# A change to a kernel

A Trainium2 kernel in raw Bass. Each change is traced through the code before it is run; then its result is given, and at the end why.

## The inputs

From the reference program:

~~~python
kernel_name = 'mk_conv_seq_d4_conv_nchw512_r4_7381de'
~~~

The reference program's inputs, by name, type and shape:

~~~text
x: float32 [16, 128, 16, 16]
L0_conv_w1: float32 [16, 256]
L0_conv_b1: float32 [16]
L0_conv_w2: float32 [128, 16]
L0_conv_b2: float32 [128]
L1_conv_reduce_w: float32 [64, 128]
L1_conv_reduce_b: float32 [64]
L1_conv_dw_w: float32 [64, 1, 3, 3]
L1_conv_dw_b: float32 [64]
L1_conv_bn_gamma: float32 [64]
L1_conv_bn_beta: float32 [64]
L1_conv_bn_mean: float32 [64]
L1_conv_bn_var: float32 [64]
L1_conv_gate_w1: float32 [8, 64]
L1_conv_gate_b1: float32 [8]
L1_conv_gate_w2: float32 [64, 8]
L1_conv_gate_b2: float32 [64]
L1_conv_temperature: float32 [8, 1, 1]
L1_conv_post_w: float32 [128, 128]
L1_conv_post_b: float32 [128]
L2_conv_gamma: float32 [128]
L2_conv_beta: float32 [128]
L2_conv_w_qkv: float32 [384, 128]
L2_conv_b_qkv: float32 [384]
L2_conv_w_proj: float32 [128, 128]
L2_conv_b_proj: float32 [128]
L3_conv_Wq: float32 [128, 128, 3, 3]
L3_conv_Wk: float32 [128, 128, 3, 3]
L3_conv_Wv: float32 [128, 128, 3, 3]
L3_conv_Wc: float32 [128, 128, 3, 3]
L3_conv_gamma: float32 [128]
L3_conv_beta: float32 [128]
~~~

## The kernel

This version passes the check below. Parts that the changes do not touch are left out, as marked.

~~~python
from contextlib import ExitStack
import numpy as np
import concourse.bass as bass
from concourse import mybir
N, C, H, W = 16, 128, 16, 16
HW = H * W
PAIRS = N // 2
PX = 2 * HW
P = 128
CH = HW // P
HID0 = 2 * C // 16
MID = C // 2
HID1 = MID // 8
HEADS = 8
DH = C // HEADS
SLOT = 32
QUADS = HEADS * SLOT // P
TAPS = 9
PW = W + 2
GC = C // 32
GPX = P // N
BATCH = 4
BATCHES = HW // GPX // BATCH
L2_SCALE = DH ** -0.5
L3_SCALE = float(1.0 / np.sqrt(np.float32(C)))
FAR = -1e30
STAGE = {1: 0, 3: 1, 4: 2, 5: 3, 6: 4, 7: 5, 9: 6, 10: 7, 11: 8, 13: 9, 14: 10, 15: 11, 16: 12, 17: 13, 18: 14,
         20: 15, 21: 16}
STAGES = 17
SLOTS = 3 * HEADS
TAPS_IN = [0, 0, 0, 1, 2, 2, 2, 2, 3, 1, 1, 1, 1, 1, 1, 0, 3, 1, 1, 1, 1, 1, 1, 0]
CONV_OUT = {7: 0, 14: 1, 22: 2}
LAG = 2
OUT_SLOT = 2 * HEADS + LAG
F32 = mybir.dt.float32
F32R = mybir.dt.float32r
ALU = mybir.AluOpType
ACT = mybir.ActivationFunctionType
X = mybir.AxisListType.X
SMALL = [("ident", P), ("lo_rows", 1), ("hi_rows", 1), ("one_row", 1), ("sign_b", 1),
         ("w1x", HID0), ("w1o", HID0), ("w2", C), ("b1", 1), ("b2", 1),
         ("reduce_w", MID), ("reduce_b", 1), ("dw", TAPS), ("dw_b", 1), ("bn_gamma", 1), ("bn_beta", 1),
         ("bn_mean", 1), ("bn_var", 1), ("gb1", 1), ("gb2", 1), ("bq", QUADS), ("bv", 1), ("bproj", 1),
         ("wproj", C),
         ("gw1", 2 * HID1), ("gw2", P), ("fwd", CH * 2 * P), ("mask1", P), ("mask3", P), ("group", P),
         ("mean_all", P), ("inv_aa", HW), ("inv_bb", HW), ("inv_ab", HW), ("even_a", HW), ("even_b", HW),
         ("temp", 1), ("post1", C), ("post2", C), ("post_b", 1), ("combine", 2 * SLOT),
         ("gn_gamma", 1), ("gn_beta", 1), ("wq", QUADS * P), ("wk", QUADS * P),
         ("bk", QUADS), ("wv", C), ("ln_gamma", 1), ("ln_beta", 1)]
AT, _o = {}, 0
for _n, _w in SMALL:
    AT[_n] = (_o, _o + _w)
    _o += _w
SMALL_W = _o
FIRST_W = AT["gw1"][0]
def program(nc, x, small, convs, out):
    with ExitStack() as ctx:
        def sb(name, shape, dt=F32):
            return ctx.enter_context(nc.sbuf_tensor(name, shape, dt))
        def sem(name):
            return ctx.enter_context(nc.semaphore(name))
        cst = sb("cst", [P, SMALL_W])
        def c(name, rows=P, r0=0):
            a, b = AT[name]
            return cst[r0:r0 + rows, a:b]
        w_stage = sb("w_stage", [P, TAPS * C])
        w_hi = sb("w_hi", [P, 3, TAPS, C], F32R)
        w_lo = sb("w_lo", [P, 3, TAPS, C], F32R)
        neg_b2 = sb("neg_b2", [P, 1])
        neg_gb2 = sb("neg_gb2", [P, 1])
        bn_scale = sb("bn_scale", [P, 1])
        bn_shift = sb("bn_shift", [P, 1])
        bn_tmp = sb("bn_tmp", [P, 2])
        bq_lo = sb("bq_lo", [P, QUADS])
        proj_bias = sb("proj_bias", [P, 1])
# ... lines 76 to 165 left out
        w3 = qk[:, :, :, :].rearrange("p s q x -> p (s q x)")
        w3_hi, w3_lo = w3[:, 0:TAPS * C], w3[:, TAPS * C:2 * TAPS * C]
        virt = qkv3[0]
        act3 = qkv3[1]
# ... lines 170 to 179 left out
        bank = [ctx.enter_context(nc.psum_tensor(f"bank{n}", [P, 512], F32)) for n in range(8)]
        FRONT = (0, 1)
        S_BANK = 2
        ST_BANK = (3, 4)
        O_BANK = (5, 6)
        H_BANK = (S_BANK, FRONT[1])
        CONV = 7
        def s_bank(n):
            if n < HEADS:
                return O_BANK[n % 2]
            return O_BANK[1] if n < HEADS + HEADS // 2 + LAG and n % 2 else S_BANK
        def s_before(n):
            return max([k + 1 for k in range(n) if s_bank(k) == s_bank(n)], default=0)
# ... lines 193 to 199 left out
        o0_done, o0_scaled, diff0_done, sum_x_done = sem("o0_done"), sem("o0_scaled"), sem("diff0_done"), sem("sum_x_done")
        hid0_done, hid0_relu, z0_done, z0_exp = sem("hid0_done"), sem("hid0_relu"), sem("z0_done"), sem("z0_exp")
        z0_chain, x1_done = sem("z0_chain"), sem("x1_done")
        red_done, red_copied, dw_tap, xr_done, n2_done = sem("red_done"), sem("red_copied"), sem("dw_tap"), sem("xr_done"), sem("n2_done")
        n2m_done, rn_done, xh_done = sem("n2m_done"), sem("rn_done"), sem("xh_done")
        hid1_done, hid1_relu, z1_done, z1_exp, z1_chain = sem("hid1_done"), sem("hid1_relu"), sem("z1_done"), sem("z1_exp"), sem("z1_chain")
        xht_done, xht_copied, dft_done, ab_copied = sem("xht_done"), sem("xht_copied"), sem("dft_done"), sem("ab_copied")
        b_signed_done, squares_done = sem("b_signed_done"), sem("squares_done")
        dot1_done, even_done, filt_done = sem("dot1_done"), sem("even_done"), sem("filt_done")
        logit1_done, nmax1_done, att1_exp, att1_chain = sem("logit1_done"), sem("nmax1_done"), sem("att1_exp"), sem("att1_chain")
        even_copied, filt_scaled, patt_done, patt_copied = sem("even_copied"), sem("filt_scaled"), sem("patt_done"), sem("patt_copied")
        y1_done, x2_done = sem("y1_done"), sem("x2_done")
        gn_chain, gsum_done, gvar_done, grstd_done, xn_done = sem("gn_chain"), sem("gsum_done"), sem("gvar_done"), sem("grstd_done"), sem("xn_done")
        qk_done, v_done, qk_high, qk_low, v_copied = sem("qk_done"), sem("v_done"), sem("qk_high"), sem("qk_low"), sem("v_copied")
        k_rows, v_high, p_split = sem("k_rows"), sem("v_high"), sem("p_split")
        s_done, s_max, maxt_done, maxt_copied = sem("s_done"), sem("s_max"), sem("maxt_done"), sem("maxt_copied")
        st_done, st_exp, pv_done, den_done, h_scaled = sem("st_done"), sem("st_exp"), sem("pv_done"), sem("den_done"), sem("h_scaled")
        o2_copied, ot_done, x2_res_done = sem("o2_copied"), sem("ot_done"), sem("x2_res_done")
        ht_done, ht_copied, proj_done, x3_done = sem("ht_done"), sem("ht_copied"), sem("proj_done"), sem("x3_done")
        x3_kept = sem("x3_kept")
        pad_hi_done, pad_lo_done, conv_done, conv_copied = sem("pad_hi_done"), sem("pad_lo_done"), sem("conv_done"), sem("conv_copied")
        dot3_done, v3t_done, logit3_done, nmax3_done = sem("dot3_done"), sem("v3t_done"), sem("logit3_done"), sem("nmax3_done")
        att3_exp, att3_inv_done, att3_scaled, att3t_done = sem("att3_exp"), sem("att3_inv_done"), sem("att3_scaled"), sem("att3t_done")
        att3t_copied, v3t_copied, virt_done, virt_copied = sem("att3t_copied"), sem("v3t_copied"), sem("virt_done"), sem("virt_copied")
        ln_chain, tot3_done, var3_done, rstd3_done, ln_ready = sem("ln_chain"), sem("tot3_done"), sem("var3_done"), sem("rstd3_done"), sem("ln_ready")
        act3_done, last_hi, last_lo, last_conv = sem("act3_done"), sem("last_hi"), sem("last_lo"), sem("last_conv")
        y_done, y_stored = sem("y_done"), sem("y_stored")
        def tiled(t):
            return t[:, :].rearrange("p (t n x) -> p n t x", n=N, x=GPX)
        def halves(t):
            return t[:, :, :].rearrange("p m (e k) -> p m e k", e=2)
        def after(eng, s, value):
            if not (isinstance(value, int) and value <= 0):
                eng.wait_ge(s, value)
        x_d = x.rearrange("n c h w -> c n (h w)")
        out_d = out.rearrange("n c h w -> c n (h w)")
        block = ctx.enter_context(nc.Block())
        @block.sync
        def _(sp):
            sp.dma_start(x_in[:, :, :], x_d[:, 0:2, :]).then_inc(x_loaded, 16)
            sp.dma_start(cst[:, 0:FIRST_W], small[:, 0:FIRST_W]).then_inc(cst_loaded, 16)
            sp.dma_start(cst[:, FIRST_W:], small[:, FIRST_W:]).then_inc(cst2_loaded, 16)
            for k in range(4):
                if k:
                    sp.wait_ge(w_split, k)
                sp.dma_start(w_stage[:, :], convs[:, k * TAPS * C:(k + 1) * TAPS * C]).then_inc(wst_loaded, 16)
            with sp.Fori(1, PAIRS) as i:
                sp.wait_ge(xt_done, i)
                sp.wait_ge(o0_done, i)
                sp.wait_ge(sum_x_done, i)
                sp.wait_ge(diff0_done, i)
                sp.dma_start(x_in[:, :, :], x_d[:, bass.ds(2 * i, 2), :]).then_inc(x_loaded, 16)
            with sp.Fori(0, PAIRS) as i:
                sp.wait_ge(y_done, i + 1)
                sp.dma_start(out_d[:, bass.ds(2 * i, 2), :], y[:, bass.ds(i * PX, PX)]
                             .rearrange("p (m x) -> p m x", m=2)).then_inc(y_stored, 16)
            sp.wait_ge(y_stored, 16 * PAIRS)
        @block.gpsimd
        def _(pool):
            pool.memset(pow_half[:, :], -0.5).then_inc(pool_set, 1)
            pool.memset(red[:, :, :], 0.0).then_inc(pool_set, 1)
            pool.memset(pads[:, :, :, :, :].bitcast(F32), 0.0).then_inc(pool_set, 1)
            pool.memset(nmax2[:, :, :, :, :], 0.0).then_inc(pool_set, 1)
            pool.memset(v_t[:, :, :, :, :].bitcast(F32), 0.0).then_inc(pool_set, 1)
            pool.wait_ge(vec_pre, 1)
            pool.wait_ge(pool_set, 1)
            pool.tensor_tensor(bn_tmp[:, 1:2], bn_tmp[:, 0:1], pow_half[:, 0:1], ALU.pow).then_inc(bn_pow, 1)
            def split_weights(k, hi, lo):
                pool.wait_ge(wst_loaded, 16 * (k + 1))
                pool.tensor_copy(hi, w_stage[:, :]).then_inc(w_split_hi, 1)
                pool.wait_ge(w_split_hi, k + 1)
                pool.tensor_tensor(lo, w_stage[:, :], hi.bitcast(F32), ALU.subtract).then_inc(w_split, 1)
            def parts(k):
                return [t[:, k, :, :].rearrange("p t c -> p (t c)") for t in (w_hi, w_lo)]
            def stage(k, i):
                if k == 3:
                    pool.wait_ge(o0_scaled, 2 * i + 2)
                    pool.wait_ge(x_loaded, 16 * i + 16)
                    pool.tensor_tensor(diff0[:, :, :], x_in[:, :, :], o0[:, :, :], ALU.subtract).then_inc(diff0_done, 1)
                if k == 8:
                    pool.wait_ge(n2m_done, i + 1)
                    pool.tensor_tensor(rn[:, :], n2m[:, :], pow_half[:, 0:1], ALU.pow).then_inc(rn_done, 1)
                if k == 11:
                    pool.wait_ge(ab_copied, i + 1)
                    pool.tensor_tensor(b_signed[:, :], ab[:, 1, :], c("sign_b").to_broadcast([P, P]),
                                       ALU.mult).then_inc(b_signed_done, 1)
                    pool.tensor_tensor(ab_sq[:, :, :], ab[:, :, :], ab[:, :, :], ALU.mult).then_inc(squares_done, 1)
                    pool.tensor_tensor(a_times_b[:, :], ab[:, 0, :], ab[:, 1, :], ALU.mult).then_inc(squares_done, 1)
                if k == 16:
                    pool.wait_ge(gvar_done, i + 1)
                    pool.tensor_tensor(grstd[:, :], gvar[:, :], pow_half[:, 0:2], ALU.pow).then_inc(grstd_done, 1)
            def residual(i):
                pool.wait_ge(x2_done, 2 * i + 2)
                after(pool, x3_done, 2 * i)
                pool.tensor_tensor(x2_res[:, :, :].rearrange("p m x -> p (m x)"),
                                   x2[:, :, :].rearrange("p m x -> p (m x)"),
                                   proj_bias[:, :].to_broadcast([P, PX]), ALU.add).then_inc(x2_res_done, 1)
            def keep(j):
                pool.wait_ge(pad_hi_done, 2 * j + 2)
                pool.tensor_copy(x3[:, bass.ds(j * PX, PX)],
                                 x3_pair[:, :, :].rearrange("p m x -> p (m x)")).then_inc(x3_kept, 1)
            def prob_low(j, n):
                pool.wait_ge(st_exp, 2 * HEADS * j + n + 1)
                if n >= 3:
                    pool.wait_ge(pv_done, 2 * HEADS * j + n - 2)
                pool.tensor_tensor(p_lo[:, n % 3, :, :], prob[:, n % 2, :, :], p_hi[:, n % 3, :, :].bitcast(F32),
                                   ALU.subtract).then_inc(p_split, 1)
            def slots(j, i=None, cj=None):
                before = not (isinstance(j, int) and j == 0)
                residual(j)
                for s in range(SLOTS):
                    if s == 3 and before:
                        keep(j - 1)
                    if s in (0, 4) and cj is None:
                        split_weights(1 + s // 4, *parts(1 + s // 4))
                    if s >= HEADS:
                        prob_low(j, s - HEADS)
                    if s in STAGE and i is not None:
                        stage(STAGE[s], i)
            pool.wait_ge(pool_set, 5)
# ... lines 320 to 326 left out
            slots(0, 1)
            with pool.Fori(2, PAIRS) as i:
                slots(i - 1, i, i - 2)
            slots(PAIRS - 1, None, PAIRS - 2)
            keep(PAIRS - 1)
            pool.wait_ge(pv_done, 2 * HEADS * PAIRS)
            pool.memset(v_flat.bitcast(F32), 0.0).then_inc(pool_set, 1)
            split_weights(3, w3_hi, w3_lo)
# ... lines 335 to 337 left out
        def _(act):
            def conv_copy(i, w):
                act.wait_ge(conv_done, 3 * i + w + 1)
                act.activation(tiled(qkv3[w])[:, bass.ds(2 * i, 2), :, :],
                               bank[CONV][:, :].rearrange("p (m t x) -> p m t x", m=2, x=GPX),
                               ACT.Copy).then_inc(conv_copied, 1)
            def stage(k, i):
                if k == 1:
                    act.wait_ge(e_min_done, i + 1)
                    for m in range(2):
                        act.activation(att0[:, m, :], bank[1][:, m * C:(m + 1) * C], ACT.Exp, bias=e_min[:, m:m + 1],
                                       scale=-1.0, accum_out=att0_sum[:, m:m + 1]).then_inc(att0_exp, 1)
                if k == 2:
                    act.wait_ge(att0t_done, i + 1)
                    act.activation(att0_t[:, :, :], bank[0][:, 0:2 * C], ACT.Copy).then_inc(att0t_copied, 1)
                if k == 3:
                    act.wait_ge(o0_done, i + 1)
                    act.wait_ge(att0_inv_done, i + 1)
                    after(act, x1_done, 2 * i)
                    for m in range(2):
                        act.activation(o0[:, m, :], bank[1][:, m * HW:(m + 1) * HW], ACT.Identity,
                                       scale=att0_inv[:, m:m + 1], accum_out=sum_o0[:, m:m + 1]).then_inc(o0_scaled, 1)
                if k == 4:
                    act.wait_ge(hid0_done, i + 1)
                    act.activation(hid0[:, :], bank[0][0:HID0, 0:2], ACT.Relu, bias=c("b1", HID0),
                                   scale=1.0 / HW).then_inc(hid0_relu, 1)
                if k == 5:
                    act.wait_ge(z0_done, i + 1)
                    act.activation(z0[:, :], bank[1][:, 0:2], ACT.Exp, bias=neg_b2[:, :], scale=-1.0).then_inc(z0_exp, 1)
                if k == 6:
                    act.wait_ge(red_done, i + 1)
                    act.activation(red[:, 1:H + 1, 1:W + 1], bank[0][:, 0:HW].rearrange("p (h w) -> p h w", w=W),
                                   ACT.Identity, bias=c("reduce_b")).then_inc(red_copied, 1)
                if k == 8:
                    act.wait_ge(dw_tap, TAPS * i + TAPS)
                    act.activation(xr[:, :], even[:, :], ACT.Relu, bias=bn_shift[:, :],
                                   scale=bn_scale[:, :], accum_out=sum_xr[:, :]).then_inc(xr_done, 1)
                    act.wait_ge(xr_done, i + 1)
                    act.activation(sq_junk[:, :], xr[:, :], ACT.Square, accum_out=n2[:, :]).then_inc(n2_done, 1)
                if k == 9:
                    act.wait_ge(hid1_done, i + 1)
                    act.activation(hid1[:, :], bank[1][0:2 * HID1, 0:1], ACT.Relu, bias=c("gb1", 2 * HID1),
                                   scale=1.0 / HW).then_inc(hid1_relu, 1)
                if k == 10:
                    act.wait_ge(z1_done, i + 1)
                    act.activation(z1[:, :], bank[0][:, 0:1], ACT.Exp, bias=neg_gb2[:, :], scale=-1.0).then_inc(z1_exp, 1)
                if k == 11:
                    act.wait_ge(dft_done, i + 1)
                    act.activation(ab[:, :, :], bank[0][:, 0:2 * P], ACT.Copy).then_inc(ab_copied, 1)
                if k == 12:
                    act.wait_ge(even_done, i + 1)
                    act.activation(even[:, :], bank[0][:, 0:HW], ACT.Copy).then_inc(even_copied, 1)
                    act.wait_ge(nmax1_done, i + 1)
                    act.activation(att1[:, :], logit1[:, :], ACT.Exp, bias=nmax1[:, :],
                                   accum_out=att1_sum[:, :]).then_inc(att1_exp, 1)
                if k == 13:
                    act.wait_ge(filt_done, i + 1)
                    act.wait_ge(z1_chain, 3 * i + 3)
                    act.activation(filt[:, :], bank[1][:, 0:HW], ACT.Identity, scale=fscale[:, :]).then_inc(filt_scaled, 1)
            def o2_copy(j, m, half):
                act.wait_ge(pv_done, 2 * HEADS * j + HEADS * m + HEADS // 2 * (half + 1))
                after(act, ot_done, 2 * j + m)
                act.activation(o2[:, QUADS * half:QUADS * (half + 1), :].rearrange("p q x -> p (q x)"),
                               bank[O_BANK[half]][:, :], ACT.Copy).then_inc(o2_copied, 1)
            def h_copy(j, m):
                act.wait_ge(ht_done, 2 * j + m + 1)
                act.activation(h_c[:, m, :], bank[H_BANK[m]][:, 0:HW], ACT.Copy).then_inc(ht_copied, 1)
            def qk_high_parts(i, what):
                for q in range(QUADS):
                    if what == "q":
                        act.wait_ge(qk_done, 4 * i + q + 1)
                        act.activation(q_hm[:, q, :], bank[FRONT[q]][:, :], ACT.Identity, bias=bq_lo[:, q:q + 1],
                                       scale=c("lo_rows")).then_inc(qk_high, 1)
                    else:
                        act.wait_ge(qk_done, 4 * i + QUADS + q + 1)
                        act.activation(k_hi[:, q, :], bank[ST_BANK[q]][:, :], ACT.Identity,
                                       bias=c("bk")[:, q:q + 1]).then_inc(qk_high, 1)
            def slots(j, i=None, cj=None):
                for s in range(SLOTS):
                    n = s - HEADS
                    if s == 1 and not (isinstance(j, int) and j == 0):
                        h_copy(j - 1, 1)
                    if n >= 0:
                        scores = bank[ST_BANK[n % 2]][:, :]
                        act.wait_ge(st_done, 2 * HEADS * j + n + 1)
                        if n >= 3:
                            act.wait_ge(pv_done, 2 * HEADS * j + n - 2)
                        act.activation(p_hi[:, n % 3, :, :], scores, ACT.Exp, scale=L2_SCALE)
                        if n >= 2:
                            act.wait_ge(p_split, 2 * HEADS * j + n - 1)
                        act.activation(prob[:, n % 2, :, :], scores, ACT.Exp, scale=L2_SCALE).then_inc(st_exp, 1)
                    if n == HEADS // 2 + LAG - 1 or n == HEADS + HEADS // 2 + LAG - 1:
                        o2_copy(j, n // HEADS, 0)
                    if n == HEADS + LAG - 1:
                        o2_copy(j, 0, 1)
                    if s == OUT_SLOT + 1:
                        h_copy(j, 0)
                    if s in CONV_OUT and cj is not None:
                        conv_copy(cj, CONV_OUT[s])
                    if s in STAGE and i is not None:
                        stage(STAGE[s], i)
                if i is not None:
                    qk_high_parts(i, "q")
                o2_copy(j, 1, 1)
                if i is not None:
                    qk_high_parts(i, "k")
            act.wait_ge(vec_set, 5)
            act.wait_ge(cst_loaded, 16)
            act.wait_ge(pool_set, 7)
            for k in range(STAGES):
                stage(k, 0)
            qk_high_parts(0, "q")
            qk_high_parts(0, "k")
            slots(0, 1)
            with act.Fori(2, PAIRS) as i:
                slots(i - 1, i, i - 2)
            slots(PAIRS - 1, None, PAIRS - 2)
            h_copy(PAIRS - 1, 1)
            for w in range(3):
                conv_copy(PAIRS - 1, w)
            for b in range(BATCHES + 1):
                if b < BATCHES:
                    act.wait_ge(nmax3_done, b + 1)
                    if b >= 2:
                        act.wait_ge(att3_scaled, b - 1)
                    for g in range(BATCH):
                        act.activation(att3[b % 2][:, g * P:(g + 1) * P], logit3[b % 2][:, g * P:(g + 1) * P], ACT.Exp,
                                       bias=nmax3[:, b % 2, g:g + 1],
                                       accum_out=att3_sum[:, b % 2, g:g + 1]).then_inc(att3_exp, 1)
                    act.wait_ge(v3t_done, b + 1)
                    if b >= 2:
                        act.wait_ge(virt_done, b - 1)
                    act.activation(v3_t[:, b % 2, :, :], bank[2 + b % 2][:, :], ACT.Copy).then_inc(v3t_copied, 1)
                if b >= 1:
                    act.wait_ge(att3t_done, b)
                    act.activation(att3_t[(b - 1) % 2], bank[4 + (b - 1) % 2][:, :], ACT.Copy).then_inc(att3t_copied, 1)
            act.wait_ge(ln_ready, 1)
            with act.Fori(0, N) as n:
                act.activation(act3[:, bass.ds(n * HW, HW)].rearrange("p (t x) -> p t x", x=GPX),
                               tiled(virt)[:, bass.ds(n, 1), :, :], ACT.Relu, bias=lb[:, bass.ds(n, 1)],
                               scale=la[:, bass.ds(n, 1)]).then_inc(act3_done, 1)
        @block.vector
        def _(dve):
            dve.memset(ones_r[:, :].bitcast(F32), 1.0).then_inc(vec_set, 1)
            dve.wait_ge(cst_loaded, 16)
            dve.tensor_scalar(bn_tmp[:, 0:1], c("bn_var"), 1e-5, None, ALU.add).then_inc(vec_pre, 1)
            dve.tensor_scalar(neg_b2[:, :], c("b2"), -1.0, None, ALU.mult).then_inc(vec_set, 1)
            dve.tensor_scalar(neg_gb2[:, :], c("gb2"), -1.0, None, ALU.mult).then_inc(vec_set, 1)
            dve.tensor_scalar(bq_lo[:, :], c("bq"), c("lo_rows"), None, ALU.mult).then_inc(vec_set, 1)
            dve.tensor_tensor(bn_shift[:, :], c("dw_b"), c("bn_mean"), ALU.subtract).then_inc(vec_pre, 1)
            dve.wait_ge(bn_pow, 1)
            dve.tensor_tensor(bn_scale[:, :], bn_tmp[:, 1:2], c("bn_gamma"), ALU.mult).then_inc(vec_pre, 1)
            dve.wait_ge(vec_pre, 3)
            dve.scalar_tensor_tensor(bn_shift[:, :], bn_shift[:, :], bn_scale[:, :], c("bn_beta"),
                                     ALU.mult, ALU.add).then_inc(vec_set, 1)
            dve.wait_ge(bias_mm, 1)
            dve.tensor_tensor(proj_bias[:, :], bank[CONV][:, 0:1], c("bproj"), ALU.add).then_inc(vec_set, 1)
            dve.wait_ge(vec_set, 6)
            dve.wait_ge(pool_set, 7)
            def stage(k, i):
                if k == 0:
# ... lines 499 to 519 left out
                if k in (6, 7, 8):
                    dve.wait_ge(red_copied, i + 1)
                    for t in range(3 * (k - 6), 3 * (k - 5)):
                        tap = red[:, t // 3:t // 3 + H, t % 3:t % 3 + W]
                        wt = c("dw")[:, t:t + 1]
                        if t == 0:
                            dve.tensor_scalar(dwa, tap, wt, None, ALU.mult).then_inc(dw_tap, 1)
                        else:
                            dve.wait_ge(dw_tap, TAPS * i + t)
                            dve.scalar_tensor_tensor(dwa, tap, wt, dwa, ALU.mult,
                                                     ALU.add).then_inc(dw_tap, 1)
# ... lines 531 to 547 left out
                if k == 12:
                    if isinstance(i, int) and i == 0:
                        dve.wait_ge(cst2_loaded, 16)
                    dve.wait_ge(dot1_done, i + 1)
# ... lines 552 to 598 left out
            def qk_low_parts(i, what):
                for q in range(QUADS):
                    if what == "q":
                        dve.wait_ge(qk_high, 4 * i + q + 1)
                        dve.scalar_tensor_tensor(q_hl[:, q, :], bank[FRONT[q]][:, :], c("bq")[:, q:q + 1],
                                                 q_hm[:, q, :].bitcast(F32), ALU.add, ALU.subtract).then_inc(qk_low, 1)
                    else:
                        dve.wait_ge(qk_high, 4 * i + QUADS + q + 1)
                        dve.scalar_tensor_tensor(k_lo[:, q, :], bank[ST_BANK[q]][:, :], c("bk")[:, q:q + 1],
                                                 k_hi[:, q, :].bitcast(F32), ALU.add, ALU.subtract).then_inc(qk_low, 1)
            def values(i):
                dve.wait_ge(v_done, i + 1)
                for m in range(2):
                    v = bank[S_BANK][:, m * HW:(m + 1) * HW].rearrange("p (n a d) -> p n a d", a=2, d=DH)
                    v_m = v_t[:, m, :, :, :].rearrange("p k t (a e z) -> p (k t) a e z", a=3, e=2)
                    v_h, v_l = [v_m[:, :, 0:3:2, e, 0:DH] for e in range(2)]
                    dve.tensor_copy(v_h, v).then_inc(v_high, 1)
                    dve.wait_ge(v_high, 2 * i + m + 1)
                    dve.tensor_tensor(v_l, v, v_h.bitcast(F32), ALU.subtract).then_inc(v_copied, 1)
                for q in range(QUADS):
                    dve.wait_ge(qk_low, 4 * i + QUADS + q + 1)
                    dve.tensor_scalar(k_lo[:, q, :], k_lo[:, q, :].bitcast(F32), c("hi_rows"), c("one_row"),
                                      ALU.mult, ALU.add).then_inc(k_rows, 1)
            def join_max(j, m):
                dve.wait_ge(maxt_done, 2 * j + m + 1)
                if m:
                    dve.wait_ge(st_done, 2 * HEADS * j + HEADS)
                dve.scalar_tensor_tensor(q_max[:, :, :], q_hl[:, :, m * HW:(m + 1) * HW].bitcast(F32), c("hi_rows"),
                                         bank[ST_BANK[1]][:, :].rearrange("p (q x) -> p q x", q=QUADS),
                                         ALU.mult, ALU.add).then_inc(maxt_copied, 1)
            def row_max(j, n):
                m, h = n // HEADS, n % HEADS
                dve.wait_ge(s_done, 2 * HEADS * j + n + 1)
                col = SLOT * (h % 4) + DH
                dve.tensor_reduce(nmax2[:, m, :, h // 4, col:col + 1],
                                  bank[s_bank(n)][:, :].rearrange("p (k s) -> p k s", k=CH), X, ALU.max,
                                  negate=True).then_inc(s_max, 1)
            def normalise(j, m):
                out_h = bank[S_BANK][:, :].rearrange("p (n w) -> p n w", w=SLOT)
                dve.wait_ge(ot_done, 2 * j + m + 1)
                dve.reciprocal(den2[:, :, :].rearrange("p k h -> p (k h)"), out_h[:, :, DH]).then_inc(den_done, 1)
                dve.wait_ge(den_done, 2 * j + m + 1)
                dve.tensor_tensor(h_t[:, :, :].rearrange("p k (h d) -> p (k h) d", d=DH), out_h[:, :, 0:DH],
                                  den2[:, :, :].rearrange("p k h -> p (k h)").unsqueeze(2)
                                  .to_broadcast([P, CH * HEADS, DH]), ALU.mult).then_inc(h_scaled, 1)
            def add_x2(j, m):
                dve.wait_ge(proj_done, 2 * j + m + 1)
                dve.wait_ge(x2_res_done, j + 1)
                after(dve, x3_kept, j)
                dve.tensor_tensor(x3_pair[:, m, :], bank[H_BANK[m]][:, HW:2 * HW], x2_res[:, m, :],
                                  ALU.add).then_inc(x3_done, 1)
            def pad(j, m):
                after(dve, conv_done, 3 * j)
                dve.wait_ge(x3_done, 2 * j + m + 1)
                x3_m = x3_pair[:, m, :].rearrange("p (h w) -> p h w", w=W)
                hi, lo = [t[0][:, m, 1:H + 1, 1:W + 1] for t in (pad_hi, pad_lo)]
                dve.tensor_copy(hi, x3_m).then_inc(pad_hi_done, 1)
                dve.wait_ge(pad_hi_done, 2 * j + m + 1)
                dve.tensor_tensor(lo, x3_m, hi.bitcast(F32), ALU.subtract).then_inc(pad_lo_done, 1)
            def slots(j, i=None):
                for s in range(SLOTS):
                    if s in (HEADS, 2 * HEADS):
                        join_max(j, s // HEADS - 1)
                    if s == 2 and not (isinstance(j, int) and j == 0):
                        add_x2(j - 1, 1)
                        pad(j - 1, 1)
                    if s < 2 * HEADS:
                        row_max(j, s)
                    if s == 3:
                        qk_low_parts(j, "k")
                    if s == 5:
                        values(j)
                    if s == OUT_SLOT:
                        normalise(j, 0)
                    if s == OUT_SLOT + 2:
                        add_x2(j, 0)
                    if s in STAGE and i is not None:
                        stage(STAGE[s], i)
                if i is not None:
                    qk_low_parts(i, "q")
                pad(j, 0)
                normalise(j, 1)
            for k in range(STAGES):
                stage(k, 0)
            qk_low_parts(0, "q")
            slots(0, 1)
            with dve.Fori(2, PAIRS) as i:
                slots(i - 1, i)
            slots(PAIRS - 1)
            add_x2(PAIRS - 1, 1)
            pad(PAIRS - 1, 1)
            mask = c("mask3").unsqueeze(1).to_broadcast([P, BATCH, P])
            for b in range(BATCHES + 2):
                if b < BATCHES:
                    dve.wait_ge(dot3_done, b + 1)
                    if b >= 2:
                        dve.wait_ge(att3_exp, BATCH * (b - 1))
                    logits = logit3[b % 2].rearrange("p (g x) -> p g x", g=BATCH)
                    dve.scalar_tensor_tensor(logits, bank[b % 2][:, :].rearrange("p (g x) -> p g x", g=BATCH),
                                             L3_SCALE, mask, ALU.mult, ALU.add).then_inc(logit3_done, 1)
                    dve.wait_ge(logit3_done, b + 1)
                    dve.tensor_reduce(nmax3[:, b % 2, :], logits, X, ALU.max, negate=True).then_inc(nmax3_done, 1)
                a = b - 1
                if 0 <= a < BATCHES:
                    dve.wait_ge(att3_exp, BATCH * (a + 1))
                    after(dve, att3_scaled, a)
                    dve.reciprocal(att3_inv[:, :], att3_sum[:, a % 2, :]).then_inc(att3_inv_done, 1)
                    dve.wait_ge(att3_inv_done, a + 1)
                    if a >= 2:
                        dve.wait_ge(att3t_done, a - 1)
                    dve.tensor_tensor(att3_n[a % 2].rearrange("p (g x) -> p g x", g=BATCH),
                                      att3[a % 2].rearrange("p (g x) -> p g x", g=BATCH),
                                      att3_inv[:, :].unsqueeze(2).to_broadcast([P, BATCH, P]),
                                      ALU.mult).then_inc(att3_scaled, 1)
                a = b - 2
                if a >= 0:
                    dve.wait_ge(virt_done, a + 1)
                    dve.tensor_copy(virt[:, a * BATCH * P:(a + 1) * BATCH * P], bank[6 + a % 2][:, :]).then_inc(virt_copied, 1)
            dve.wait_ge(virt_copied, BATCHES)
            for n in range(N):
                dve.bn_stats(stats3[:, n, :], tiled(virt)[:, n, :, :]).then_inc(ln_chain, 1)
            k = N
            dve.wait_ge(ln_chain, k)
            dve.tensor_tensor(msq3[:, :, :], halves(stats3)[:, :, :, 1], halves(stats3)[:, :, :, 1],
                              ALU.mult).then_inc(ln_chain, 1)
            dve.wait_ge(ln_chain, k + 1)
            dve.scalar_tensor_tensor(halves(stats3)[:, :, :, 2], halves(stats3)[:, :, :, 2], 2.0 / HW,
                                     msq3[:, :, :], ALU.mult, ALU.add).then_inc(ln_chain, 1)
            dve.wait_ge(tot3_done, 1)
            dve.tensor_copy(tmv3[:, :, :].rearrange("p n k -> p (n k)"), bank[0][:, 0:2 * N]).then_inc(ln_chain, 1)
            dve.wait_ge(ln_chain, k + 3)
            dve.tensor_tensor(tm3[:, :], tmv3[:, :, 0], tmv3[:, :, 0], ALU.mult).then_inc(ln_chain, 1)
            dve.wait_ge(ln_chain, k + 4)
# ... lines 732 to 740 left out
            def split_act(i, s):
                dve.wait_ge(act3_done, 4 * i + 2 * s + 2)
                after(dve, last_conv, 2 * i + s - 1)
                r = act3[:, bass.ds((2 * i + s) * PX, PX)].rearrange("p (m h w) -> p m h w", m=2, w=W)
                for m in range(2):
                    dve.tensor_copy(pad_hi[s][:, m, 1:H + 1, 1:W + 1], r[:, m, :, :]).then_inc(last_hi, 1)
                dve.wait_ge(last_hi, 4 * i + 2 * s + 2)
                for m in range(2):
                    ins = dve.tensor_tensor(pad_lo[s][:, m, 1:H + 1, 1:W + 1], r[:, m, :, :],
                                            pad_hi[s][:, m, 1:H + 1, 1:W + 1].bitcast(F32), ALU.subtract)
                ins.then_inc(last_lo, 1)
            def add_residual(i, s):
                dve.wait_ge(last_conv, 2 * i + s + 1)
                dve.tensor_tensor(y[:, bass.ds((2 * i + s) * PX, PX)], bank[s][:, :],
                                  x3[:, bass.ds((2 * i + s) * PX, PX)], ALU.add).then_inc(y_done, 1)
            def last_round(i):
                split_act(i, 0)
                if not (isinstance(i, int) and i == 0):
                    add_residual(i - 1, 1)
                split_act(i, 1)
                add_residual(i, 0)
            dve.wait_ge(x3_kept, PAIRS)
            dve.wait_ge(conv_done, 3 * PAIRS)
            dve.wait_ge(pool_set, 8)
            last_round(0)
            with dve.Fori(1, PAIRS // 2) as i:
                last_round(i)
            add_residual(PAIRS // 2 - 1, 1)
        @block.tensor
        def _(pe):
            mm, tr = pe.matmul, pe.transpose
            ident = c("ident")
            def conv_taps(w, slot, dst, t0, t1, s=None):
                if w < 3:
                    hi, lo = w_hi[:, w, :, :], w_lo[:, w, :, :]
                else:
                    hi, lo = [a.rearrange("p (t c) -> p t c", t=TAPS) for a in (w3_hi, w3_lo)]
                last = None
                for t in range(t0, t1):
                    r = [p[slot][:, :, t // 3:t // 3 + H, t % 3:t % 3 + W] for p in (pad_hi, pad_lo)]
                    mm(dst, hi[:, t, :], r[0], start=(t == 0), stop=False)
                    mm(dst, hi[:, t, :], r[1], start=False, stop=False)
                    last = mm(dst, lo[:, t, :], r[0], start=False, stop=(t == TAPS - 1))
                if s is not None and t1 == TAPS:
                    last.then_inc(s, 1)
            def stage(k, i):
# ... lines 787 to 826 left out
                if k == 9:
                    if isinstance(i, int) and i == 0:
                        pe.wait_ge(cst2_loaded, 16)
                    pe.wait_ge(xr_done, i + 1)
# ... lines 831 to 876 left out
            def project(i, what):
                xn_all = xn[:, :, :].rearrange("p m x -> p (m x)")
                if what == "q":
                    pe.wait_ge(xn_done, 5 * i + 5)
                if what == "k":
                    after(pe, st_exp, 2 * HEADS * i)
                if what in "qk":
                    for q in range(QUADS):
                        dst = bank[(FRONT if what == "q" else ST_BANK)[q]][:, :]
                        mm(dst, c("w" + what)[:, q * P:(q + 1) * P], xn_all, start=True, stop=True).then_inc(qk_done, 1)
                if what == "v":
                    after(pe, h_scaled, 2 * i)
                    for m in range(2):
                        for k in range(CH):
                            o = (m * CH + k) * C
                            ins = mm(bank[S_BANK][:, o:o + C], xn[:, m, k * P:(k + 1) * P], c("wv"), start=True, stop=True)
                    ins.then_inc(v_done, 1)
            def scores(j, n):
# ... lines 895 to 901 left out
                elif s_bank(n) == S_BANK:
                    pe.wait_ge(v_copied, 2 * j + 2)
                else:
                    after(pe, o2_copied, 4 * j)
                for k in range(CH):
# ... lines 907 to 925 left out
            def maxima_t(j, m):
                pe.wait_ge(s_max, 2 * HEADS * j + HEADS * (m + 1))
                if m:
                    pe.wait_ge(st_exp, 2 * HEADS * j + HEADS)
                else:
                    pe.wait_ge(qk_low, 4 * j + 2 * QUADS)
                for q in range(QUADS):
                    for k in range(CH):
                        o = q * HW + k * P
                        ins = tr(bank[ST_BANK[1]][:, o:o + P], nmax2[:, m, k, q, :], ident)
                ins.then_inc(maxt_done, 1)
            def values(j, n):
                m, h = n // HEADS, n % HEADS
                pe.wait_ge(p_split, 2 * HEADS * j + n + 1)
                if n == 0:
                    pe.wait_ge(v_copied, 2 * j + 2)
                if h % 4 == 0:
                    after(pe, o2_copied, 4 * j + 2 * m + h // 4 - 1)
                if n == HEADS // 2:
                    pe.wait_ge(s_max, 2 * HEADS * j + HEADS + HEADS // 2 + LAG)
                t, a = h // 2, h % 2
                dst = bank[O_BANK[t // 2]][:, t % 2 * HW:(t % 2 + 1) * HW]
                for k in range(CH):
                    v = v_t[:, m, k, t, a * 2 * SLOT:a * 2 * SLOT + P]
                    mm(dst, v, p_hi[:, n % 3, k, :], start=(a == 0 and k == 0), stop=False)
                    ins = mm(dst, v, p_lo[:, n % 3, k, :], start=False, stop=(a == 1 and k == CH - 1))
                ins.then_inc(pv_done, 1)
            def result_t(j, m):
                pe.wait_ge(o2_copied, 4 * j + 2 * m + 2)
                if m:
                    pe.wait_ge(x3_done, 2 * j + 1)
                else:
                    pe.wait_ge(s_max, 2 * HEADS * (j + 1))
                for k in range(CH):
                    for t in range(2 * QUADS):
                        o = k * HW + t * 2 * SLOT
                        ins = mm(bank[S_BANK][:, o:o + 2 * SLOT], o2[:, t, k * P:(k + 1) * P], c("combine"),
                                 start=True, stop=True)
                ins.then_inc(ot_done, 1)
            def heads_t(j, m):
                pe.wait_ge(h_scaled, 2 * j + m + 1)
                for k in range(CH):
                    ins = tr(bank[H_BANK[m]][:, k * P:(k + 1) * P], h_t[:, k, :], ident)
                ins.then_inc(ht_done, 1)
            def project_out(j, m):
                pe.wait_ge(ht_copied, 2 * j + m + 1)
                mm(bank[H_BANK[m]][:, HW:2 * HW], c("wproj"), h_c[:, m, :], start=True, stop=True).then_inc(proj_done, 1)
            def convolve(j, t0, t1):
                for t in range(t0, t1):
                    if t == 0:
                        pe.wait_ge(pad_lo_done, 2 * j + 2)
                    elif t % TAPS == 0:
                        pe.wait_ge(conv_copied, 3 * j + t // TAPS)
                    conv_taps(t // TAPS, 0, bank[CONV][:, :], t % TAPS, t % TAPS + 1, conv_done)
            def slots(j, i=None, cj=None):
                before = not (isinstance(j, int) and j == 0)
                for s in range(SLOTS):
                    n = s - HEADS
                    if n in (0, HEADS):
                        maxima_t(j, n // HEADS)
                    if n >= 0 and n % HEADS:
                        scores_t(j, n)
                    if n < HEADS:
                        scores(j, s)
                    if s == 1:
                        project(j, "v")
                    if s == 1 and before:
                        heads_t(j - 1, 1)
                    if s == 2 and before:
                        project_out(j - 1, 1)
                    if cj is not None:
                        convolve(cj, sum(TAPS_IN[:s]), sum(TAPS_IN[:s + 1]))
                    if n >= LAG:
                        values(j, n - LAG)
                    if s == OUT_SLOT:
                        result_t(j, 0)
                    if s == OUT_SLOT + 1:
                        heads_t(j, 0)
                    if s == OUT_SLOT + 2:
                        project_out(j, 0)
                    if s in STAGE and i is not None:
                        stage(STAGE[s], i)
                    if n in (0, HEADS):
                        scores_t(j, n)
                values(j, 2 * HEADS - 2)
                if i is not None:
                    project(i, "q")
                values(j, 2 * HEADS - 1)
                if i is not None:
                    project(i, "k")
                result_t(j, 1)
                if cj is not None:
                    pe.wait_ge(conv_copied, 3 * cj + 3)
            pe.wait_ge(cst_loaded, 16)
            mm(bank[CONV][:, 0:1], c("wproj"), c("bv"), start=True, stop=True).then_inc(bias_mm, 1)
            pe.wait_ge(vec_set, 6)
            for k in range(STAGES):
                stage(k, 0)
            for what in "qk":
                project(0, what)
            slots(0, 1)
            pe.wait_ge(w_split, 3)
            with pe.Fori(2, PAIRS) as i:
                slots(i - 1, i, i - 2)
            slots(PAIRS - 1, None, PAIRS - 2)
            heads_t(PAIRS - 1, 1)
            project_out(PAIRS - 1, 1)
            convolve(PAIRS - 1, 0, 3 * TAPS)
            pe.wait_ge(conv_copied, 3 * PAIRS)
            pe.wait_ge(x3_done, 2 * PAIRS)
            q3, k3, v3 = qkv3
            def dots(b):
                if b >= 2:
                    pe.wait_ge(logit3_done, b - 1)
                for g in range(BATCH):
                    px = slice((b * BATCH + g) * P, (b * BATCH + g + 1) * P)
                    ins = mm(bank[b % 2][:, g * P:(g + 1) * P], q3[:, px], k3[:, px], start=True, stop=True)
                ins.then_inc(dot3_done, 1)
                if b >= 2:
                    pe.wait_ge(v3t_copied, b - 1)
                for g in range(BATCH):
                    px = slice((b * BATCH + g) * P, (b * BATCH + g + 1) * P)
                    ins = tr(bank[2 + b % 2][:, g * C:(g + 1) * C], v3[:, px], ident)
                ins.then_inc(v3t_done, 1)
            for b in range(BATCHES + 2):
                if b < BATCHES:
                    dots(b)
                a = b - 2
                if a >= 0:
                    pe.wait_ge(att3t_copied, a + 1)
                    pe.wait_ge(v3t_copied, a + 1)
                    if a >= 2:
                        pe.wait_ge(virt_copied, a - 1)
                    for g in range(BATCH):
                        ins = mm(bank[6 + a % 2][:, g * P:(g + 1) * P], v3_t[:, a % 2, g, :],
                                 att3_t[a % 2][:, g * P:(g + 1) * P], start=True, stop=True)
                    ins.then_inc(virt_done, 1)
                a = b - 1
                if 0 <= a < BATCHES:
                    pe.wait_ge(att3_scaled, a + 1)
                    if a >= 2:
                        pe.wait_ge(att3t_copied, a - 1)
                    for g in range(BATCH):
                        ins = tr(bank[4 + a % 2][:, g * P:(g + 1) * P], att3_n[a % 2][:, g * P:(g + 1) * P], ident)
                    ins.then_inc(att3t_done, 1)
            pe.wait_ge(ln_chain, N + 2)
            mm(bank[0][:, 0:2 * N], c("mean_all"), halves(stats3)[:, :, 0, 1:3], start=True, stop=False)
            mm(bank[0][:, 0:2 * N], c("mean_all"), halves(stats3)[:, :, 1, 1:3], start=False, stop=True).then_inc(tot3_done, 1)
            pe.wait_ge(ln_ready, 1)
            pe.wait_ge(w_split, 4)
            def last_convs(i):
                for s in range(2):
                    pe.wait_ge(last_lo, 2 * i + s + 1)
                    after(pe, y_done, 2 * i + s - 1)
                    conv_taps(3, s, bank[s][:, :], 0, TAPS, last_conv)
            last_convs(0)
            with pe.Fori(1, PAIRS // 2) as i:
                last_convs(i)
def constants():
# ... lines 1085 to 1092 left out
    for u in range(H):
        for v in range(W):
            if (u, v) not in seen:
                pairs.append((u, v))
                seen |= {(u, v), (-u % H, -v % W)}
    h, w = np.divmod(np.arange(HW), W)
    angle = lambda f: 2 * np.pi * ((f[0] * h + f[1] * w) % H) / H
    root = float(np.sqrt(HW))
    a = [np.cos(angle(f)) / root for f in half[:2]] + [np.sqrt(2) * np.cos(angle(f)) / root for f in pairs]
# ... lines 1102 to 1116 left out
_OUT = ((N, C, H, W), "float32")
def kernel(**inputs):
    import numpy as _np
    import concourse.bacc as _bacc
    from concourse import mybir as _mybir
    from concourse.bass_utils import run_bass_kernel_spmd as _run
    a = {k: _np.asarray(v) for k, v in inputs.items()}
    col = lambda v: v.reshape(-1, 1)
    twice = lambda v: _np.concatenate([v, v], 0)
    q_rows = _np.array([[3 * DH * (4 * q + s // SLOT) + s % DH for s in range(P)] for q in range(QUADS)])
    v_rows = _np.array([3 * DH * h + 2 * DH + d for h in range(HEADS) for d in range(DH)])
# ... lines 1128 to 1137 left out
    t["reduce_b"] = twice(col(a["L1_conv_reduce_b"]))
    t["dw"] = twice(a["L1_conv_dw_w"].reshape(MID, TAPS))
    for k in ("dw_b", "bn_gamma", "bn_beta", "bn_mean", "bn_var"):
        t[k] = twice(col(a["L1_conv_" + k]))
# ... lines 1142 to 1155 left out
    for k, (b, e) in AT.items():
        small[:t[k].shape[0], b:e] = t[k]
    convs = _np.concatenate([a["L3_conv_W" + k].transpose(1, 2, 3, 0).reshape(C, TAPS * C) for k in "qkvc"], 1)
    arrays = {"x": _np.ascontiguousarray(a["x"]), "small": small, "convs": _np.ascontiguousarray(convs)}
    nc = _bacc.Bacc("TRN2", target_bir_lowering=False, num_devices=1)
    ap = {k: nc.dram_tensor(k, v.shape, _mybir.dt.from_np(v.dtype), kind="ExternalInput").ap()
          for k, v in arrays.items()}
    out = nc.dram_tensor("out", _OUT[0], _mybir.dt.from_np(_np.dtype(_OUT[1])), kind="ExternalOutput").ap()
# ... lines 1164 to 1167 left out
~~~

## The check

Each version is built for the chip and then run in the instruction-level simulator with its race detector on. The run must end, and the outputs must be finite and agree with the reference within bounds. A version can fail by a data race, a semaphore race, a deadlock, NaN or inf, wrong values, a read of memory that it has not written, or a refusal by the build. The simulator fills memory that was never written with NaN and refuses most reads of bytes that still belong to an earlier tile.

## Change 1, to the kernel above

~~~diff
--- before.py
+++ after.py
@@ -30,6 +30,7 @@
 SLOTS = 3 * HEADS
 TAPS_IN = [0, 0, 0, 1, 2, 2, 2, 2, 3, 1, 1, 1, 1, 1, 1, 0, 3, 1, 1, 1, 1, 1, 1, 0]
 CONV_OUT = {7: 0, 14: 1, 22: 2}
+TAPS_END = (2, 1, 3, 2)
 LAG = 2
 OUT_SLOT = 2 * HEADS + LAG
 F32 = mybir.dt.float32
@@ -239,16 +240,23 @@
             sp.dma_start(x_in[:, :, :], x_d[:, 0:2, :]).then_inc(x_loaded, 16)
             sp.dma_start(cst[:, 0:FIRST_W], small[:, 0:FIRST_W]).then_inc(cst_loaded, 16)
             sp.dma_start(cst[:, FIRST_W:], small[:, FIRST_W:]).then_inc(cst2_loaded, 16)
-            for k in range(4):
+            def load_weights(k):
                 if k:
                     sp.wait_ge(w_split, k)
                 sp.dma_start(w_stage[:, :], convs[:, k * TAPS * C:(k + 1) * TAPS * C]).then_inc(wst_loaded, 16)
-            with sp.Fori(1, PAIRS) as i:
+            def load_x(i):
                 sp.wait_ge(xt_done, i)
                 sp.wait_ge(o0_done, i)
                 sp.wait_ge(sum_x_done, i)
                 sp.wait_ge(diff0_done, i)
                 sp.dma_start(x_in[:, :, :], x_d[:, bass.ds(2 * i, 2), :]).then_inc(x_loaded, 16)
+            load_weights(0)
+            load_weights(1)
+            load_x(1)
+            load_weights(2)
+            load_weights(3)
+            with sp.Fori(2, PAIRS) as i:
+                load_x(i)
             with sp.Fori(0, PAIRS) as i:
                 sp.wait_ge(y_done, i + 1)
                 sp.dma_start(out_d[:, bass.ds(2 * i, 2), :], y[:, bass.ds(i * PX, PX)]
@@ -432,7 +440,7 @@
                         o2_copy(j, 0, 1)
                     if s == OUT_SLOT + 1:
                         h_copy(j, 0)
-                    if s in CONV_OUT and cj is not None:
+                    if s in CONV_OUT and cj is not None and not (i is None and CONV_OUT[s] == 2):
                         conv_copy(cj, CONV_OUT[s])
                     if s in STAGE and i is not None:
                         stage(STAGE[s], i)
@@ -453,6 +461,7 @@
                 slots(i - 1, i, i - 2)
             slots(PAIRS - 1, None, PAIRS - 2)
             h_copy(PAIRS - 1, 1)
+            conv_copy(PAIRS - 2, 2)
             for w in range(3):
                 conv_copy(PAIRS - 1, w)
             for b in range(BATCHES + 1):
@@ -979,6 +988,7 @@
                     conv_taps(t // TAPS, 0, bank[CONV][:, :], t % TAPS, t % TAPS + 1, conv_done)
             def slots(j, i=None, cj=None):
                 before = not (isinstance(j, int) and j == 0)
+                taps = 3 * TAPS - (sum(TAPS_END) if i is None else 0)
                 for s in range(SLOTS):
                     n = s - HEADS
                     if n in (0, HEADS):
@@ -994,7 +1004,7 @@
                     if s == 2 and before:
                         project_out(j - 1, 1)
                     if cj is not None:
-                        convolve(cj, sum(TAPS_IN[:s]), sum(TAPS_IN[:s + 1]))
+                        convolve(cj, min(sum(TAPS_IN[:s]), taps), min(sum(TAPS_IN[:s + 1]), taps))
                     if n >= LAG:
                         values(j, n - LAG)
                     if s == OUT_SLOT:
@@ -1010,11 +1020,17 @@
                 values(j, 2 * HEADS - 2)
                 if i is not None:
                     project(i, "q")
-                values(j, 2 * HEADS - 1)
-                if i is not None:
+                    values(j, 2 * HEADS - 1)
                     project(i, "k")
-                result_t(j, 1)
-                if cj is not None:
+                    result_t(j, 1)
+                    if cj is not None:
+                        pe.wait_ge(conv_copied, 3 * cj + 3)
+                else:
+                    for k, step in enumerate((lambda: values(j, 2 * HEADS - 1), lambda: result_t(j, 1),
+                                              lambda: heads_t(j, 1), lambda: project_out(j, 1))):
+                        convolve(cj, taps, taps + TAPS_END[k])
+                        taps += TAPS_END[k]
+                        step()
                     pe.wait_ge(conv_copied, 3 * cj + 3)
             pe.wait_ge(cst_loaded, 16)
             mm(bank[CONV][:, 0:1], c("wproj"), c("bv"), start=True, stop=True).then_inc(bias_mm, 1)
@@ -1028,8 +1044,6 @@
             with pe.Fori(2, PAIRS) as i:
                 slots(i - 1, i, i - 2)
             slots(PAIRS - 1, None, PAIRS - 2)
-            heads_t(PAIRS - 1, 1)
-            project_out(PAIRS - 1, 1)
             convolve(PAIRS - 1, 0, 3 * TAPS)
             pe.wait_ge(conv_copied, 3 * PAIRS)
             pe.wait_ge(x3_done, 2 * PAIRS)
~~~

### Trace

1. The hunks in order.
- Constants: a new `TAPS_END = (2, 1, 3, 2)`, sum 8.
- SP queue: the weight loads become `load_weights(k)` and the x loads `load_x(i)`. The order becomes weights 0, 1, x 1, weights 2, 3, then `sp.Fori(2, PAIRS)` of `load_x`. Touches `w_stage`, `x_in`, `wst_loaded`, `x_loaded`.
- ACT `slots`: `conv_copy(cj, 2)` is skipped when `i is None`. It comes back as `conv_copy(PAIRS - 2, 2)` after `h_copy(PAIRS - 1, 1)`. Touches `bank[7]`, `conv_copied`.
- PE `slots`: in the last call the taps are capped at 27 - 8 = 19.
- PE tail: with `i is None`, the four steps `values(j, 15)`, `result_t(j, 1)`, `heads_t(j, 1)`, `project_out(j, 1)` each follow a share of the remaining taps. The two calls after `slots` are removed.

2. SP order: can the new sequence stall? `load_weights(1)` waits `w_split` >= 1, from the split of weights 0, whose call is not printed (lines 320 to 326 left out). `load_x(1)` waits `xt_done`, `o0_done`, `sum_x_done` and `diff0_done` >= 1. These belong to pair 0's stages, and every engine's printed code runs `stage(k, 0)` before `slots(0, 1)` (Pool's call is in the left-out lines). `load_weights(2)` waits `w_split` >= 2, from `split_weights(1, ...)` at slot 0 of Pool's `slots(0, 1)`, which needs `wst_loaded` 32, already issued. `load_weights(3)` waits 3, from slot 4, which needs 48, that is load 2. No ring appears in the printed lines.

3. SP order: does the earlier `load_x(1)` overwrite `x_in` too soon? It keeps all four waits that `load_x` used before. Those cover `diff0`, with the line `pool.tensor_tensor(diff0[:, :, :], x_in[:, :, :], ...).then_inc(diff0_done, 1)`, and three others whose instructions are in left-out parts. For pair 2 and later nothing else guarded the buffer either. `w_stage` keeps its `w_split` wait per load, and `wst_loaded` has one DMA in flight at a time, so the Trainium skill's warning in "DMA: Bandwidth & Descriptors" about two DMAs in flight sharing one semaphore does not bite: load k follows `w_split` k, and each split follows `wst_loaded` 16k. No fault found here.

4. Tap arithmetic in the last call, `slots(7, None, 6)`. Cumulative sums of `TAPS_IN` after each slot: 0, 0, 0, 1, 3, 5, 7, 9 (slot 7), 12, 13, 14, 15, 16, 17, 18 (slot 14), 18, 21 (slot 16), 22, ... 27. Capped at 19, slot 16 runs `convolve(6, 18, 19)`, and later slots run empty ranges. Tap 18 waits `conv_copied` >= 3 * 6 + 2 = 20. ACT reaches that at slot 14 with `conv_copy(6, 1)`, since entries 0 and 1 of `CONV_OUT` are still taken. The tail then has 19 to 21, 21 to 22, 22 to 25, 25 to 27: eight taps, none lost, none repeated. The accumulation group in `bank[7]` starts at tap 18 and stops at tap 26, with no other writer to that bank between. The lambdas are called at once, so `j` and `k` bind as meant.

5. ACT: does moving the third copy block anything? ACT's tail is `o2_copy(7, 1, 1)`, `h_copy(7, 1)`, `conv_copy(6, 2)`, then the three copies for pair 7. `h_copy(7, 1)` waits `ht_done` >= 16, that is `heads_t(7, 1)`. `conv_copy(6, 2)` waits `conv_done` >= 21. The PE's `pe.wait_ge(conv_copied, 3 * cj + 3)`, 21, comes after all four steps. Between these two engines alone: PE issues `heads_t`, then two taps, then `project_out`, which waits `ht_copied` >= 16 from `h_copy(7, 1)`. That is consistent, provided `heads_t(7, 1)` can start.

6. What lets `heads_t(7, 1)` start? It waits `h_scaled` >= 2 * 7 + 1 + 1 = 16. `h_scaled` rises once per `normalise`, two per pair, so 16 needs `normalise(7, 1)`. On DVE the end of `slots` is:
`pad(j, 0)`
`normalise(j, 1)`
In that order, with j = 7. `pad(7, 0)` begins with `after(dve, conv_done, 3 * j)`, that is `conv_done` >= 21.

7. When does `conv_done` reach 21? `conv_taps` increments only `if s is not None and t1 == TAPS`, once per nine taps, three per pair. After pair 5 it is 18. Pair 6's taps 8 and 17 give 19 and 20. Only tap 26 gives 21. In the new tail, the taps issued before `heads_t(7, 1)` reach 19 + 2 + 1 + 3 = 25, so taps 0 to 24. Taps 25 and 26 belong to k = 3, whose `convolve(cj, 25, 27)` is issued after `heads_t` has been issued.

8. Does the queue let taps 25 and 26 pass the waiting `heads_t`? The wait `pe.wait_ge(h_scaled, 16)` stands in PE program order ahead of them. "TensorE: Matmul & The Clock Gate" in the Trainium skill says that only LDWEIGHTS may be pulled ahead and that matmuls stay in program order. So tap 26 cannot complete while that wait is unmet.

9. The ring, then: PE waits at `heads_t(7, 1)` for `h_scaled` 16; DVE must run `normalise(7, 1)` for that, but stands in `pad(7, 0)` on `conv_done` 21; `conv_done` 21 needs PE's tap 26, queued behind `heads_t(7, 1)`. Could another increment serve? `conv_done` is passed only by `convolve`, and pair 7's convolution comes still later on PE. `h_scaled` has one incrementing line. Neither semaphore is incremented elsewhere in printed code, and the left-out parts hold neither `pad`, `normalise` nor the tail.

10. Check against the version before: there tap 26 ran at slot 22, ahead of everything in the tail, so `pad(7, 0)` was released before `heads_t(7, 1)` was reached. In the loop trips, j = 1 to 6, `i` is given, the cap is 27, and `heads_t(j, 1)` runs in the next call's slot 1, so those trips are not affected. The ring forms only in the last call.

11. Other places. ACT sits at `h_copy(7, 1)` on `ht_done` 16, a victim and not a cause. Pool's `keep(7)` waits `pad_hi_done` 16 and stays waiting as well. The new operands are the existing ones, so no legality question arises.

12. Weighing: the SP reorder and the tap counts showed no fault in the printed lines. The ring of step 9 depends on no timing; it closes on every schedule, in the final pair, before the last stage and any output. The forecast is a hang with PE, DVE, ACT and Pool all waiting.

Verdict before the run: it deadlocks (chance of passing: 3 in 100).

### Result

The version deadlocked.

~~~text
DeadlockException: Deadlock detected!
simulate(): machine quiescent with 42 timeline(s) still parked — deadlock:
  core 0 I-1658: parked on SemWait { wait: SyncWait { sync_type: semaphore, id: 194, ant_name: Some("conv_done"), wait_mode: sem_ge_imm, wait_value: Some(21), wait_reg: None }, receive_overhead_ns: 11 }
  core 0 I-3166: parked on SemWait { wait: SyncWait { sync_type: semaphore, id: 183, ant_name: Some("h_scaled"), wait_mode: sem_ge_imm, wait_value: Some(16), wait_reg: None }, receive_overhead_ns: 29 }
  core 0 I-3591: parked on SemWait { wait: SyncWait { sync_type: semaphore, id: 217, ant_name: Some("y_done"), wait_mode: sem_ge_reg, wait_value: None, wait_reg: Some("SP_tmp_90") }, receive_overhead_ns: 0 }
[cut]
~~~

## Trying a fix

Step 9 found this ring. I-1658 is parked on `conv_done` 21, the wait in `pad(7, 0)`; I-3166 is parked on `h_scaled` 16, the wait in `heads_t(7, 1)`. A repair must let `normalise(7, 1)` run before that pad; this keeps every tap of the new tail.

~~~diff
--- before.py
+++ after.py
@@ -686,6 +686,10 @@
                 if i is not None:
                     qk_low_parts(i, "q")
-                pad(j, 0)
-                normalise(j, 1)
+                if i is not None:
+                    pad(j, 0)
+                    normalise(j, 1)
+                else:
+                    normalise(j, 1)
+                    pad(j, 0)
             for k in range(STAGES):
                 stage(k, 0)
~~~

`normalise(7, 1)` needs only `ot_done` 16, which `result_t(7, 1)` gives before `heads_t(7, 1)`. Then `h_scaled` 16 frees the PE, tap 26 raises `conv_done` to 21, and `pad(7, 0)` follows. `h_t` is safe through `x3_done` 15, and counts stay the same. The pads keep their `conv_done` wait. A second fault could sit in the left-out lines that the reordered x and weight loads meet, but none shows in print. Chance of passing: 92 in 100.

The patched version passed the check.

The pass confirms that the ring is gone and that no second fault hid behind it in the simulator; it was not run on a chip. The patch cures the fault. It gives up `pad(7, 0)` ahead of `normalise(7, 1)`. "A repair must let" is too strong: moving the last two taps before `heads_t(j, 1)` would also break the ring. "needs only `ot_done` 16" leaves out `dve.wait_ge(den_done, 2 * j + m + 1)`, met by its own reciprocal.

## Why change 1 failed

An engine passes its waits in program order, so an increment queued behind a wait cannot release anything that this wait depends on. The rule comes from the queue order of PE and DVE in the code. Before the change, tap 26 ran at slot 22, ahead of `heads_t(7, 1)`, and that kept the two waits apart.

By the code's waits a chip would be harmed too (not run): the Trainium skill's page "Debugging Trainium Hangs" names unsatisfiable semaphore waits as a cause of hangs.

The trace in hindsight. The forecast of a deadlock was right, and steps 6 to 9 decided it and hold.

Step 2 rested on left-out lines for the first split and Pool's pair 0 stages. Step 3 rested on them for three of the four x-load waits. Step 4's "no other writer to that bank between" leans on the left-out `scores_t`.

The patched version keeps the SP reorder and the tap split, and its pass shows that both can stand in a version that passes; no run tested either alone. The shown part of the message does not confirm step 12's ACT and Pool waits; it also shows a wait on `y_done`.

To carry over. When work is moved later on one engine's queue, list each semaphore it increments and find every wait for that count; then check that no wait now placed ahead of the moved work depends on that work, directly or through an instruction queued behind such a wait.
